# A change to a kernel

A Trainium2 kernel in raw Bass. Each change is traced through the code before it is run; then its result is given, and at the end why.

## The inputs

The reference program's inputs, by name, type and shape:

~~~text
x: float32 [8, 112, 512]
ctx_2048: float32 [8, 375, 512]
itok_BxS_0_1023: int32 [8, 112]
L0_attn_q1_w: float32 [512, 512]
L0_attn_k1_w: float32 [512, 512]
L0_attn_q2_w: float32 [512, 512]
L0_attn_k2_w: float32 [512, 512]
L0_attn_v_w: float32 [512, 512]
L0_attn_o_w: float32 [512, 512]
L0_attn_lambda_param: float32 [16]
L0_xattn_W_kvc: float32 [512, 128]
L0_xattn_W_dq: float32 [512, 192]
L0_xattn_W_uq: float32 [192, 2048]
L0_xattn_W_qr: float32 [192, 1024]
L0_xattn_W_uk: float32 [128, 2048]
L0_xattn_W_kr: float32 [128, 64]
L0_xattn_W_uv: float32 [128, 2048]
L0_xattn_W_o: float32 [2048, 512]
L0_ffn_w_gate: float32 [1408, 512]
L0_ffn_w_up: float32 [1408, 512]
L0_ffn_w_down: float32 [512, 1408]
L0_ffn_up_reorder_index: int32 [512]
L0_ffn_down_reorder_index: int32 [1408]
~~~

## The kernel

This version passes the check below. Parts that the changes do not touch are left out, as marked.

~~~python
from contextlib import ExitStack
import numpy as np
import concourse.bass as bass
from concourse import mybir
ALU = mybir.AluOpType
ACT = mybir.ActivationFunctionType
F32 = mybir.dt.float32
BF16 = mybir.dt.bfloat16
I32 = mybir.dt.int32
U32 = mybir.dt.uint32
AX = mybir.AxisListType
P = 128
B, T, D = 8, 112, 512
DC = D // P
NH, HD = 16, 32
HG = 4
NJ = NH // HG
NPROJ = 5
LK = 375
KTILES, KROWS = 3, 125
KVC, QC, ROPE, XHD = 128, 192, 64, 128
QH = QC // 2
# ... lines 23 to 27 left out
TROWS = LK + 1
# ... lines 29 to 31 left out
FCH = [(0, 512), (512, 512), (1024, 384)]
# ... lines 33 to 45 left out
class Chain:
    def __init__(self, eng, sem):
        self.eng, self.sem, self.base, self.n = eng, sem, 0, 0
# ... lines 49 to 54 left out
    def turned(self, start, steps, per):
        assert self.n == per, (self.n, per)
# ... lines 57 to 126 left out
def build(nc, a, out):
# ... lines 128 to 130 left out
    with top:
        def sem(name):
            return top.enter_context(nc.semaphore(name))
# ... lines 134 to 139 left out
        wdq = keep("wdq", [P, DC, QC])
        wqn = keep("wqn", [QH, 2, NH, XHD])
        gate_w = keep("gate_w", [P, DC, F], BF16)
        up_w = keep("up_w", [P, DC, F], BF16)
# ... lines 144 to 169 left out
        idx_out = sem("idx_out")
        idx_go = sem("idx_go")
        pool_chain = sem("pool_chain")
        count = Chain(nc.gpsimd, pool_chain)
        def fetch(pool, b, half, i):
            pool.tensor_copy(idx_b[half][:], row_idx[:, bass.ds(b * NT, NT)]).then_inc(idx_out, 1)
            pool.wait_ge(idx_out, b + 1)
            pool.sem_inc(idx_go, 1)
            for t in range(NT):
                pool.indirect_dma_start(rows_kv[half][:, t, :], None, table[:],
                                        bass.IndirectOffsetOnAxis(idx_b[half][:, t:t + 1], 0))\
                    .then_inc(rows_in[half], 16)
            pool.wait_ge(rows_in[half], 16 * NT * (i + 1))
            pool.sem_inc(idx_go, 1)
            k = rows_kv[half][:, :, KVC:KW].rearrange("p t (s r) -> p t s r", s=2)
            pool.tensor_tensor(turned[:, :, 0, :], k[:, :, 1, :], sin_q[:, :, 0, :], ALU.mult)
            count(pool.tensor_tensor(turned[:, :, 1, :], k[:, :, 0, :], sin_q[:, :, 1, :], ALU.mult))
            count(pool.tensor_tensor(k, k, cos_q[:], ALU.mult))
            pool.tensor_tensor(k, k, turned[:], ALU.add).then_inc(rows_rot, 1)
        NORM_STEPS = (range(0, B - 1), range(B - 1, B))
        def norm_variance(dve, step):
            bs = NORM_STEPS[step]
            for b in bs:
                last = dve.bn_aggr(mv[:, b, :], stats[:, b, :])
            chain(last)
            chain(dve.tensor_scalar(rstd[:, bs[0]:bs[-1] + 1], mv[:, bs[0]:bs[-1] + 1, 1], EPS, None, ALU.add))
            dve.nop().then_inc(var_set, 1)
        def norm_deviation(act, before, step):
            bs = NORM_STEPS[step]
            act.wait_ge(var_set, before + step + 1)
            act.activation(rstd[:, bs[0]:bs[-1] + 1], rstd[:, bs[0]:bs[-1] + 1], ACT.Sqrt).then_inc(std_set, 1)
        def normalise_x(dve, before, step, done=None):
            bs = NORM_STEPS[step]
            dve.wait_ge(std_set, before + step + 1)
            chain(dve.reciprocal(rstd[:, bs[0]:bs[-1] + 1], rstd[:, bs[0]:bs[-1] + 1]))
            for b in bs:
                last = dve.tensor_scalar(x_all[:, b, :], x_all[:, b, :], mv[:, b, 0:1], rstd[:, b:b + 1],
                                         ALU.subtract, ALU.mult)
                if done is not None:
                    last.then_inc(done, 1)
            if done is None:
                chain(last)
        weights = top.enter_context(ExitStack())
        w_in = weights.enter_context(nc.sbuf_tensor("w_in", [P, NPROJ, DC, D], F32))
        order = weights.enter_context(nc.sbuf_tensor("order", [P, FC], I32))
        order_c = [weights.enter_context(nc.sbuf_tensor(f"order_c{k}", [P, 1], I32)) for k in range(2)]
        EARLY = B // 2
        w_in_sem = sem("w_in_sem")
        w_out_sem = sem("w_out_sem")
        with ExitStack() as st:
            def sb(name, shape, dt=F32):
                return st.enter_context(nc.sbuf_tensor(name, shape, dt))
            def ps(name, shape, dt=F32):
                return st.enter_context(nc.psum_tensor(name, shape, dt))
            ctx_uq = sb("ctx_uq", [P, NH * QC])
            ctx_t = [ctx_uq[:, k * DC * LK:(k + 1) * DC * LK].rearrange("p (c n) -> p c n", c=DC) for k in range(2)]
            wuq_t = ctx_uq[:].rearrange("p (h n) -> p h n", h=NH)
            wuk_t = sb("wuk_t", [P, NH, KVC])
            wkvx = sb("wkvx", [P, DC, 2 * P])
            wkvc_t = sb("wkvc_t", [P, D])
            wkr2 = sb("wkr2", [P, 2 * ROPE])
            rope_k = sb("rope_k", [KROWS, KTILES, 2 * ROPE])
            key_rows = [sb(f"key_rows{k}", [KROWS, KTILES, KW]) for k in range(2)]
            rot = sb("rot", [KROWS, KTILES, 2 * ROPE])
            mean_row = [sb(f"mean_row{k}", [1, KW]) for k in range(2)]
            pieces = Pieces(sb, sem, chain, ident, "", DOWN_LO, (2 * D, F), 3)
            seg_i = sb("seg_i", [T, B * NG], I32)
            seg_k = sb("seg_k", [P, B * NT], I32)
            seg_f = sb("seg_f", [P, B * NT])
            row_c = sb("row_c", [P, 2])
            row_base = sb("row_base", [P, B * NT])
            key_ps = ps("key_ps", [P, 2, 1024])
            join_ps = ps("join_ps", [P, 2, 512])
            mean_ps = join_ps[0:1, 1, 0:KW]
            piece_ps = ps("piece_ps", [P, 2, 512])
            ctx_in = [sem(f"ctx_in{k}") for k in range(2)]
            key_mm = sem("key_mm")
            mean_mm = sem("mean_mm")
            kvc_out = sem("kvc_out")
            rope_out = sem("rope_out")
# ... lines 250 to 261 stand in the diff
                return key_ps[0:KROWS, half, 0:768].rearrange("p (k n) -> p k n", k=KTILES)
            @block.sync
            def _(sp):
                for t_, n_ in ((wkvc_t, "w_kvc_t"), (wkr2, "w_kr2")):
                    sp.dma_start(t_[:], a[n_]).then_inc(weights_in, 16)
                sp.dma_start(wkvx[:, :, 0:P], a["w_kvc"]).then_inc(weights_in, 16)
                sp.dma_start(ctx_t[0], a["ctx_t"][0]).then_inc(ctx_in[0], 16)
                for t_, n_ in ((ident, "ident"), (identb, "identb"), (off_mask, "off_mask"),
                               (rope_k, "rope_k"), (row_c, "row_c"), (row_base, "row_base"),
                               (seg_i, "seg_rows"), (seg_k, "seg_keys")):
                    sp.dma_start(t_[:], a[n_]).then_inc(consts_in, 16)
                sp.dma_start(ctx_t[1], a["ctx_t"][1]).then_inc(ctx_in[1], 16)
                def store_keys(b, half):
                    sp.wait_ge(kvc_out, b + 1)
                    sp.wait_ge(rope_out, b + 1)
                    sp.dma_start(table_rows[b, 0:LK].rearrange("(k p) n -> p k n", k=KTILES),
                                 key_rows[half][:]).then_inc(table_out[half], 16)
                def store_mean(b, half):
                    sp.wait_ge(mean_out, b + 1)
                    sp.dma_start(table_rows[b, LK:TROWS], mean_row[half][:]).then_inc(table_out[half], 16)
                def turn(b, half, first=False):
                    sp.wait_ge(key_mm, b + 1)
                    sp.dma_start(ctx_t[half], a["ctx_t"][b + 2]).then_inc(ctx_in[half], 16)
                    if not first:
                        sp.dma_start(w_in[:, bass.ds(b - 1, 1)], a["w_in"][bass.ds(b - 1, 1)]
                                     .rearrange("m p c n -> p m c n")).then_inc(w_in_sem, 16)
                    store_keys(b, half)
                    if not first:
                        store_mean(b - 1, 1 - half)
                turn(0, 0, True)
                turn(1, 1)
                with sp.Fori(1, B // 2 - 1) as i:
# ... lines 294 to 303 stand in the diff
                sp.dma_start(x_all[:], a["x"].rearrange("b t d -> t b d")).then_inc(x_in, 16)
                sp.dma_start(wdq[:], a["w_dq"]).then_inc(xwq_in, 16)
                for half in range(2):
                    sp.wait_ge(table_out[half], B // 2 * KV_DMAS)
            @block.gpsimd
            def _(pool):
                pool.memset(ones[:], 1.0).then_inc(ones_set, 1)
                pool.dma_start(order[:], a["order"]).then_inc(ord_in, 16)
                pool.wait_ge(ord_in, 16)
                pieces.gather(pool, order, order_c[0], 0, 0, GU, a)
                pool.dma_start(pieces.raw[DOWN][:], a["w_down"][0]).then_inc(pieces.raw_in[DOWN], 16)
                with pool.Fori(1, EARLY) as i:
                    pool.wait_ge(pieces.scaled, 4 * i - 2)
                    pool.sem_inc(pieces.gathers, 1)
                    pieces.gather(pool, order, order_c[0], i, i, GU, a)
                    pool.wait_ge(pieces.scaled, 4 * i)
                    pool.sem_inc(pieces.gathers, 1)
                    pool.dma_start(pieces.raw[DOWN][:], a["w_down"][i]).then_inc(pieces.raw_in[DOWN], 16)
            @block.scalar
            def _(act):
                act.sem_inc(pieces.piece_out, 2)
                act.wait_ge(join_mm, 1)
                act.activation(wkvx[:, :, P:2 * P], join_ps[:, 0, :].rearrange("p (c n) -> p c n", c=DC),
                               ACT.Copy).then_inc(join_out, 1)
                def scale_pair(b, kind):
                    for m, (at, end) in enumerate(COLS[kind]):
                        src = pieces.raw[GU][:, m * D:(m + 1) * D] if kind == GU else pieces.raw[DOWN][:, at:end]
                        pieces.scale(act, 2 * b + m, src, m, m if kind == GU else 2)
                def store_pair(b, i, kind):
                    for m, (at, end) in enumerate(COLS[kind]):
                        cols = bass.ds(i * P, P)
                        if kind == GU:
                            w, s = (gate_w, gate_s) if m == 0 else (up_w, up_s)
                            pieces.store(act, 2 * b + m, D, piece_ps[:, m, :], w[:, :, cols], s[:, cols])
                        else:
                            pieces.store(act, 2 * b + m, end - at, piece_ps[:, m, :],
                                         down_w[:, at // P:end // P, cols], down_s[:, cols] if m == 0 else None)
                def store_mean(b, half):
                    act.wait_ge(mean_mm, b + 1)
                    act.activation(mean_row[half][:], mean_ps, ACT.Copy, scale=1.0 / LK).then_inc(mean_out, 1)
                def turn(b, half, i, peeled=False):
                    scale_pair(b, half)
                    act.wait_ge(key_mm, b + 1)
                    if not peeled:
                        act.wait_ge(table_out[half], i * KV_DMAS)
                    act.activation(key_rows[half][:, :, 0:KVC], keys_of(half)[:, :, 0:KVC],
                                   ACT.Copy).then_inc(kvc_out, 1)
                    if not (peeled and half == 0):
                        store_mean(b - 1, 1 - half)
                        store_pair(b - 1, i - 1 + half, 1 - half)
                turn(0, 0, 0, True)
                turn(1, 1, 0, True)
                with act.Fori(1, B // 2) as i:
                    for half in range(2):
                        turn(2 * i + half, half, i)
                store_mean(B - 1, 1)
                store_pair(B - 1, EARLY - 1, DOWN)
                for k in range(NH // 2):
                    act.wait_ge(join_mm, k + 2)
                    act.activation(wqn[:, :, 2 * k:2 * k + 2, :],
                                   join_ps[0:QH, k % 2, :].rearrange("p (h j n) -> p j h n", h=2, j=2),
                                   ACT.Copy).then_inc(join_out, 1)
            @block.tensor
            def _(pe):
                pe.sem_inc(pieces.piece_mm, 2)
                pe.wait_ge(weights_in, 16 * 3)
                for c in range(DC):
                    mm = pe.matmul(join_ps[:, 0, c * P:(c + 1) * P], wkvc_t[:, c * P:(c + 1) * P], wkr2[:],
                                   start=True, stop=True)
                mm.then_inc(join_mm, 1)
                pe.wait_ge(join_out, 1)
                pe.wait_ge(ones_set, 1)
                def mean(b, half, first=False):
                    pe.wait_ge(kvc_out, b + 1)
                    pe.wait_ge(rope_out, b + 1)
                    if not first:
                        pe.wait_ge(mean_out, b)
                    for k in range(KTILES):
                        mm = pe.matmul(mean_ps, ones[0:KROWS, 0:1], key_rows[half][:, k, :],
                                       start=(k == 0), stop=(k == KTILES - 1))
                    mm.then_inc(mean_mm, 1)
                def turn_pair(b, kind):
                    for m, (at, end) in enumerate(COLS[kind]):
                        pe.wait_ge(pieces.piece_out, 2 * b + m + 1)
                        pieces.transpose(pe, 2 * b + m, end - at, m, piece_ps[:, m, :], identb, ones,
                                         kind == GU or m == 0)
                def turn(b, half, i, first=False):
                    pe.wait_ge(ctx_in[half], 16 * (i + 1))
                    if not (isinstance(b, int) and b < 2):
                        pe.wait_ge(rope_out, b - 1)
                    for k in range(KTILES):
                        for c in range(DC):
                            mm = pe.matmul(key_ps[0:KROWS, half, k * 256:(k + 1) * 256],
                                           ctx_t[half][:, c, k * KROWS:(k + 1) * KROWS], wkvx[:, c, :],
                                           start=(c == 0), stop=(c == DC - 1))
                    mm.then_inc(key_mm, 1)
                    if not first:
                        mean(b - 1, 1 - half, isinstance(b, int) and b == 1)
                        turn_pair(b - 1, 1 - half)
                turn(0, 0, 0, True)
                pe.wait_ge(consts_in, 16 * 8)
                turn(1, 1, 0)
                with pe.Fori(1, B // 2) as i:
                    for half in range(2):
# ... lines 408 to 418 stand in the diff
                            mm = pe.matmul(join_ps[0:QH, k % 2, n * P:(n + 1) * P],
                                           wuq_t[:, 2 * k + h, j * QH:(j + 1) * QH], wuk_t[:, 2 * k + h, :],
                                           start=True, stop=True)
                    mm.then_inc(join_mm, 1)
            @block.vector
            def _(dve):
                dve.sem_inc(pieces.quant, 2)
                def pair(b, kind, count, first=False):
                    raw = pieces.raw[kind]
                    if kind == GU:
                        dve.wait_ge(pieces.raw_in[GU], 32 * count)
                        pieces.inverse(dve, raw[:, 0:D], 0)
                        if not first:
                            pieces.round(dve, 2 * b - 1, F - DOWN_LO, 1)
                        pieces.inverse(dve, raw[:, D:2 * D], 1)
                        pieces.round(dve, 2 * b, D, 0, 0)
                    else:
                        dve.wait_ge(pieces.raw_in[DOWN], 16 * count)
                        pieces.inverse(dve, raw[:], 2, 2)
                        pieces.round(dve, 2 * b - 1, D, 1, 1)
                        pieces.round(dve, 2 * b, DOWN_LO, 0, 2)
                def rotate_keys(b, half, i, peeled=False):
                    if not peeled:
                        dve.wait_ge(table_out[half], i * KV_DMAS)
                    dve.wait_ge(kvc_out, b + 1)
                    chain(dve.tensor_tensor(rot[:], keys_of(half)[:, :, KVC:KVC + 2 * ROPE], rope_k[:], ALU.mult))
                    dve.tensor_tensor(key_rows[half][:, :, KVC:KW], rot[:, :, 0:ROPE], rot[:, :, ROPE:2 * ROPE],
                                      ALU.add).then_inc(rope_out, 1)
                dve.wait_ge(consts_in, 16 * 8)
                pair(0, GU, 1, True)
                rotate_keys(0, 0, 0, True)
                pair(1, DOWN, 1)
                rotate_keys(1, 1, 0, True)
                PER = (3 + 3 + 2 + 2) + (3 + 2 + 2) + 2
                start = chain.value
                with dve.Fori(1, B // 2) as i:
                    chain.turn(start, i - 1, PER)
                    for kind in (GU, DOWN):
                        pair(2 * i + kind, kind, i + 1)
                        rotate_keys(2 * i + kind, kind, i)
                chain.turned(start, B // 2 - 1, PER)
                pieces.round(dve, 2 * B - 1, F - DOWN_LO, 1)
                chain(dve.tensor_copy(seg_f[:], seg_k[:]))
                chain(dve.tensor_scalar(seg_f[:], seg_f[:], row_c[:, 0:1], 0.0, ALU.add, ALU.max))
                chain(dve.tensor_scalar(seg_f[:], seg_f[:], float(LK - 1), row_c[:, 1:2], ALU.min, ALU.mult))
                chain(dve.tensor_tensor(row_idx[:], seg_f[:], row_base[:], ALU.add))
                chain(dve.tensor_copy(seg_rows[:], seg_i[:]))
        with ExitStack() as st:
            def sb(name, shape, dt=F32):
                return st.enter_context(nc.sbuf_tensor(name, shape, dt))
            def ps(name, shape, dt=F32):
                return st.enter_context(nc.psum_tensor(name, shape, dt))
            w_out = sb("w_out", [P, DC, D])
            x_t = [sb(f"x_t{k}", [P, DC, T]) for k in range(2)]
            qk = [[sb(f"qk{m}{k}", [P, NJ, T]) for k in range(2)] for m in range(4)]
            v = [sb(f"v{k}", [T, D]) for k in range(2)]
            prob = [sb(f"prob{k}", [T, HG, 2, T]) for k in range(2)]
            att = [sb(f"att{k}", [T, HG, T]) for k in range(2)]
            att_t = [sb(f"att_t{k}", [T, HG, T]) for k in range(2)]
            o_t = sb("o_t", [P, NJ, T])
            lam = sb("lam", [T, NJ, HG])
            smax = sb("smax", [T, HG, 2])
            ssum = sb("ssum", [T, HG, 2])
            sinv = sb("sinv", [T, HG, 2])
            gu = Pieces(sb, sem, chain, ident, "gu_", D, (2 * D, 2 * D), 2)
            assert EARLY + B - 1 == FC
            proj_ps = ps("proj_ps", [P, 2, 512])
            score_ps = ps("score_ps", [T, HG, 512])
            att_ps = ps("att_ps", [T, 512])
            o_ps = ps("o_ps", [P, 512])
            lam_in = sem("lam_in")
            xt_in = [sem(f"xt_in{k}") for k in range(2)]
            proj_mm = sem("proj_mm")
            proj_out = sem("proj_out")
            score_mm = sem("score_mm")
            score_sub = sem("score_sub")
            prob_exp = sem("prob_exp")
            att_set = sem("att_set")
            att_turn = sem("att_turn")
            att_out = sem("att_out")
# ... lines 499 to 507 left out
            def _(sp):
# ... lines 509 to 514 left out
                with sp.Fori(1, B // 2) as i:
# ... lines 516 to 520 left out
            def _(pool):
                for half in range(2):
                    gu.gather(pool, order, order_c[half], EARLY + half, half, half, a)
                with pool.Fori(1, (B - 2) // 2) as i:
# ... lines 525 to 535 left out
            def _(pe):
                def project(b, half, i, m, bank):
                    if m == 0:
                        pe.wait_ge(xt_in[half], 16 * (i + 1))
                    if m == V:
                        for c in range(DC):
                            mm = pe.matmul(proj_ps[0:T, bank, :], x_t[half][:, c, :], w_in[:, V, c, :],
                                           start=(c == 0), stop=(c == DC - 1))
                    else:
                        for j in range(NJ):
                            for c in range(DC):
                                mm = pe.matmul(proj_ps[:, bank, j * T:(j + 1) * T],
                                               w_in[:, m, c, j * P:(j + 1) * P], x_t[half][:, c, :],
                                               start=(c == 0), stop=(c == DC - 1))
# ... lines 550 to 589 left out
                def batch(b, half, i, first=False, last=False):
                    def ahead(m, bank):
                        if not last:
                            project(b + 1, 1 - half, i + half, m, bank)
                    scores(b, half, 0, first)
                    if not first:
                        turn(b - 1, 2)
                    project(b, half, i, V, 0)
                    if not (first or last):
                        pe.wait_ge(gu.piece_out, 2 * b + 1)
                    ahead(0, 1)
                    if not first:
                        heads_out(b - 1, 1 - half, 2)
                    scores(b, half, 1)
                    if not first:
                        turn(b - 1, 3)
                    pe.wait_ge(proj_out, projected(b, V))
                    ahead(1, 0)
                    if not first:
                        if last:
                            pe.wait_ge(gu.piece_out, 2 * b + 1)
                        else:
                            pe.wait_ge(proj_out, projected(b + 1, 0))
                        piece(2 * b - 1, 1)
                        heads_out(b - 1, 1 - half, 3)
                    scores(b, half, 2)
                    turn(b, 0, first)
                    if not last:
                        pe.wait_ge(proj_out, projected(b + 1, 1))
                    if not first:
                        join_heads(b - 1)
                        if not last:
                            pe.wait_ge(gu.piece_out, 2 * b + 2)
                    ahead(2, 1)
                    heads_out(b, half, 0, first)
                    scores(b, half, 3)
                    turn(b, 1)
                    if not first:
                        pe.wait_ge(y_out, b)
                    ahead(3, 0)
                    if not last:
                        pe.wait_ge(proj_out, projected(b + 1, 2))
                        piece(2 * b, 0)
                    heads_out(b, half, 1)
# ... lines 634 to 642 left out
                with pe.Fori(1, B // 2 - 1) as i:
# ... lines 644 to 652 left out
            def _(act):
# ... lines 654 to 676 left out
                def batch(b, half, first=False, last=False):
                    def ahead(m, bank):
                        if not last:
                            store(b + 1, 1 - half, m, bank)
                    if not first:
                        store_att(b - 1, 2)
                    exp(b, 0)
                    store(b, half, V, 0)
                    ahead(0, 1)
                    if not first:
                        store_att(b - 1, 3)
                    exp(b, 1)
                    if not last:
                        scale_piece(b, half, 0)
                    ahead(1, 0)
                    if not first:
                        store_piece(b - 1, 1, up_w, up_s)
                        store_heads(b - 1)
                    store_att(b, 0)
                    exp(b, 2)
                    ahead(2, 1)
                    store_att(b, 1)
                    exp(b, 3)
                    ahead(3, 0)
                    if not last:
                        scale_piece(b, half, 1)
                        store_piece(b, 0, gate_w, gate_s)
# ... lines 704 to 708 left out
                with act.Fori(1, B // 2 - 1) as i:
# ... lines 710 to 719 left out
            def _(dve):
# ... lines 721 to 744 left out
                def batch(b, half, i, first=False, last=False):
                    shift(b, 0)
                    if not first:
                        combine(b - 1, 3)
                    if not last:
                        inverse(b, half, i, 0)
                    shift(b, 1)
                    combine(b, 0)
                    if not last:
                        gu.round(dve, 2 * b, D, 0, 0)
                    shift(b, 2)
                    combine(b, 1)
                    if not first:
                        add_y(b - 1)
                    if last:
                        norm_variance(dve, 0)
                    else:
                        inverse(b, half, i, 1)
                    shift(b, 3)
                    combine(b, 2)
                    if not last:
                        gu.round(dve, 2 * b + 1, D, 1, 1)
# ... lines 767 to 773 left out
                with dve.Fori(1, B // 2 - 1) as i:
# ... lines 775 to 790 left out
        xq_t = keep("xq_t", [P, B, DC, T], BF16)
        xq_s = keep("xq_s", [T, B])
        with ExitStack() as st:
# ... lines 794 to 797 left out
            wvo = sb("wvo", [P, NH, D])
            wuv_t = sb("wuv_t", [P, NH, KVC])
            wqr = sb("wqr", [QH, 2, NH * ROPE])
            q_all = sb("q_all", [P, 2, T, NH])
            k_t = sb("k_t", [P, 2, NG * GK])
            x_b = sb("x_b", [T, D])
            xb_t = sb("xb_t", [P, DC, T])
# ... lines 805 to 809 left out
            oc_t = sb("oc_t", [P, NG, GQ, NH])
# ... lines 811 to 846 left out
            assert len(START) % RING == 0 and len(TURN) % RING == 0
# ... lines 848 to 858 left out
            def last_user(b, m):
                back, n = 0, m - RING
                while True:
# ... lines 862 to 868 left out
                    else:
                        assert back == 0
# ... lines 871 to 878 left out
            def _(pool):
# ... lines 880 to 884 left out
                with pool.Fori(1, B // 2) as i:
# ... lines 886 to 895 left out
            def _(pe):
# ... lines 897 to 905 left out
                def turn_x(b, m, batch, direct=False):
# ... lines 907 to 910 left out
                    for c in range(DC):
                        mm = pe.transpose(r[:, c * T:(c + 1) * T], x[:, c * P:(c + 1) * P], ident[0:T, 0:T])
                    mm.then_inc(fill, 1)
                def make_qc(b, m):
                    r = bank(b, m)
                    stored(b, m - 1)
                    for j in range(2):
                        for c in range(DC):
                            mm = pe.matmul(r[0:QH, j * T:(j + 1) * T], wdq[:, c, j * QH:(j + 1) * QH], xb_t[:, c, :],
                                           start=(c == 0), stop=(c == DC - 1))
# ... lines 921 to 976 left out
                def join_heads(b):
# ... lines 978 to 980 left out
                    for h in range(NH):
                        mm = pe.matmul(r[0:T, :], oc[:, :, h], wvo[:, h, :], start=(h == 0), stop=(h == NH - 1))
                    mm.then_inc(fill, 1)
                def turn_rounded_x(b, m, batch):
                    r = bank(b, m)
                    pe.wait_ge(xq_set, batch + 1)
                    for c in range(DC):
# ... lines 988 to 1012 left out
                for h in range(NH):
# ... lines 1014 to 1017 left out
                pe.wait_ge(vo_out, NH)
                turn(0, 0)
                turn(1, 1)
                with pe.Fori(1, LOOPED // 2) as i:
# ... lines 1022 to 1034 left out
            def _(act):
# ... lines 1036 to 1041 left out
                def store_x(b, m):
                    store(b, m, xb_t[:], width=DC * T, u=DC)
# ... lines 1044 to 1071 left out
                def store_rounded_x(b, m, batch):
                    act.wait_ge(fill, filled(b, m))
                    src = ring[:, m % RING, :].bitcast(BF16)[:, 0:DC * P].rearrange("p (c t) -> p c t", c=DC)
# ... lines 1075 to 1083 left out
                for h in range(NH):
                    act.wait_ge(vo_mm, h + 1)
                    act.activation(wvo[:, h, :], s_ps[:, (h % 2) * 512:(h % 2 + 1) * 512], ACT.Copy).then_inc(vo_out, 1)
                with act.Fori(0, LOOPED) as b:
# ... lines 1088 to 1111 left out
            def _(dve):
# ... lines 1113 to 1119 left out
                def window(b):
# ... lines 1121 to 1124 left out
                    chain(dve.scalar_tensor_tensor(outside[:], mask[:], float(LK - 1), outside[:], ALU.is_gt, ALU.max))
# ... lines 1126 to 1164 left out
                    chain(magic_add(dve, xy, xmag))
                    magic_sub(dve, xq[:], xy, xmag).then_inc(xq_set, 1)
                chain(dve.tensor_scalar(windowed[:], seg_rows[:], 0.0, None, ALU.is_ge))
                chain(dve.scalar_tensor_tensor(windowed[:], seg_rows[:], float(LK - 1 + SPAN - 1), windowed[:],
                                               ALU.is_le, ALU.mult))
                dve.wait_ge(pads_set, 2)
                window(0)
                rotary_queries(-1, AHEAD0 + 6)
                shift(0)
                window(1)
                normalise(0)
                rotary_queries(-1, AHEAD1 + 7)
                start = chain.value
                PER = 2 + 4 + 2 + 1 + 8 + 2
                with dve.Fori(0, LOOPED) as b:
                    chain.turn(start, b, PER)
                    shift(b + 1)
                    window(b + 2)
                    normalise(b + 1)
                    add_y(b)
                    normalise_and_round(b)
                    rotary_queries(b, QR)
                chain.turned(start, LOOPED, PER)
                shift(B - 1)
                normalise(B - 1)
                add_y(B - 2)
                normalise_and_round(B - 2)
                add_y(B - 1)
                normalise_and_round(B - 1, last=True)
        if STOP == 2:
            dump(nc, x_all, out)
            return
        with ExitStack() as st:
            def sb(name, shape, dt=F32):
                return st.enter_context(nc.sbuf_tensor(name, shape, dt))
            def ps(name, shape, dt=F32):
                return st.enter_context(nc.psum_tensor(name, shape, dt))
            gate = sb("gate", [T, 2, 512])
            upv = sb("upv", [T, 2, 512])
            hid = [sb(f"hid{k}", [T, F]) for k in range(2)]
            hy = sb("hy", [T, F])
            hmag = sb("hmag", [T, F])
            hq = sb("hq", [T, F], BF16)
            hq_t = sb("hq_t", [P, FC, T], BF16)
            ysum = sb("ysum", [T, D])
            xs_b = [sb(f"xs_b{k}", [T, 1]) for k in range(2)]
            hs = [sb(f"hs{k}", [T, 4]) for k in range(2)]
            gu_ps = ps("gu_ps", [T, 2, 2, 512])
            ht_ps = ps("ht_ps", [P, 2048], BF16)
            y3_ps = ps("y3_ps", [T, 512])
            gu_mm = sem("gu_mm")
            gu_out = sem("gu_out")
            gate_set = sem("gate_set")
            silu_out = sem("silu_out")
            hid_go = sem("hid_go")
            hid_set = sem("hid_set")
            hinv_set = sem("hinv_set")
            h_scaled = sem("h_scaled")
            hq_set = sem("hq_set")
            ht_mm = sem("ht_mm")
            ht_out = sem("ht_out")
            y3_mm = sem("y3_mm")
            y3_out = sem("y3_out")
            normed = sem("normed")
            stored = sem("stored")
            NCH = len(FCH)
            block = st.enter_context(nc.Block())
            @block.sync
            def _(sp):
                for b in range(B):
                    sp.wait_ge(normed, b + 1)
                    sp.dma_start(out[b], x_all[:, b, :]).then_inc(stored, 16)
                sp.wait_ge(stored, 16 * B)
            @block.tensor
            def _(pe):
                def gate_up(b, half, n):
                    at, width = FCH[n]
                    pe.wait_ge(gu_out, NCH * b + n + 1)
                    for m, w in enumerate((gate_w, up_w)):
                        for c in range(DC):
# ... lines 1245 to 1257 stand in the diff
                    for c in range(FC):
                        mm = pe.matmul(y3_ps[:], hq_t[:, c, :], down_w[:, c, :], start=(c == 0), stop=(c == FC - 1))
# ... lines 1260 to 1273 stand in the diff
                    g = gate[:, (NCH * half + n) % 2, 0:FCH[n][1]]
                    act.wait_ge(gate_set, NCH * b + n + 1)
                    act.activation(g, g, ACT.Silu).then_inc(silu_out, 1)
                def batch(b, half, last=False):
                    act.wait_ge(hinv_set, b + 1)
                    act.activation(hmag[:], hid[half][:], ACT.Copy, scale=hs[half][:, 3:4])
                    act.activation(hy[:], hid[half][:], ACT.Copy, scale=hs[half][:, 2:3]).then_inc(h_scaled, 1)
                    if not last:
                        for n in range(NCH):
                            silu(b + 1, 1 - half, n)
                    act.wait_ge(ht_mm, b + 1)
                    act.activation(hq_t[:], ht_ps[:, 0:FC * P].rearrange("p (c t) -> p c t", c=FC)[:, :, 0:T],
                                   ACT.Copy).then_inc(ht_out, 1)
                act.sem_inc(h_scaled, 2)
                for n in range(NCH):
                    silu(0, 0, n)
                with act.Fori(0, B // 2 - 1) as i:
                    for half in range(2):
                        batch(2 * i + half, half)
                batch(B - 2, 0)
                batch(B - 1, 1, True)
                norm_deviation(act, 2 + B, 0)
                norm_deviation(act, 2 + B, 1)
            @block.gpsimd
            def _(pool):
                def hidden(b, half, n):
                    at, width = FCH[n]
                    k = (NCH * half + n) % 2
                    if n == 0:
                        pool.wait_ge(h_scaled, b + 1)
                    pool.wait_ge(silu_out, NCH * b + n + 1)
                    pool.wait_ge(gu_out, NCH * b + n + 3)
                    pool.sem_inc(hid_go, 1)
                    pool.tensor_tensor(hid[half][:, at:at + width], gate[:, k, 0:width], upv[:, k, 0:width],
                                       ALU.mult).then_inc(hid_set, 1)
                pool.sem_inc(hid_set, 2)
                with pool.Fori(0, B // 2) as i:
                    for half in range(2):
                        for n in range(NCH):
                            hidden(2 * i + half, half, n)
            @block.vector
            def _(dve):
                def scales(b, half):
                    s, at = hs[half], FCH[-1][0]
                    dve.wait_ge(hid_set, NCH * b + NCH + 1)
                    dve.tensor_reduce(s[:, 0:1], hid[half][:, 0:at], AX.X, ALU.max, apply_absolute_value=True)
                    dve.wait_ge(hid_set, NCH * b + NCH + 2)
                    chain(dve.tensor_reduce(s[:, 1:2], hid[half][:, at:F], AX.X, ALU.max, apply_absolute_value=True))
                    chain(dve.tensor_scalar(s[:, 1:2], s[:, 1:2], s[:, 0:1], 1.0 / FP8_MAX, ALU.max, ALU.mult))
                    chain(dve.reciprocal(s[:, 2:3], s[:, 1:2]))
                    dve.tensor_scalar(s[:, 3:4], s[:, 2:3], 2.0 ** 20, None, ALU.mult).then_inc(hinv_set, 1)
                def round_to(q, y, mag, signal):
                    chain(magic_bits(dve, mag[:].bitcast(U32)))
                    chain(magic_add(dve, y[:], mag[:]))
                    magic_sub(dve, q[:], y[:], mag[:]).then_inc(signal, 1)
                def gated(b, half, n):
                    at, width = FCH[n]
                    k = (NCH * half + n) % 2
                    if n == 0:
                        chain(dve.tensor_copy(xs_b[half][:], xq_s[:, bass.ds(b, 1)]))
                    dve.wait_ge(gu_mm, NCH * b + n + 1)
                    dve.wait_ge(hid_set, NCH * b + n + 1)
                    dve.scalar_tensor_tensor(gate[:, k, 0:width], gu_ps[:, k, 0, 0:width], xs_b[half][:, 0:1],
                                             gate_s[:, at:at + width], ALU.mult, ALU.mult).then_inc(gate_set, 1)
                    dve.scalar_tensor_tensor(upv[:, k, 0:width], gu_ps[:, k, 1, 0:width], xs_b[half][:, 0:1],
                                             up_s[:, at:at + width], ALU.mult, ALU.mult).then_inc(gu_out, 1)
                def add_y(b, half):
                    dve.wait_ge(y3_mm, b + 1)
                    chain(dve.scalar_tensor_tensor(ysum[:], y3_ps[:], hs[half][:, 1:2], down_s[:], ALU.mult, ALU.mult))
                    dve.nop().then_inc(y3_out, 1)
                    x = x_all[:, b, :]
                    chain(dve.tensor_tensor(x, x, ysum[:], ALU.add))
                    chain(dve.bn_stats(stats[:, b, :], x))
                def batch(b, half, first=False, last=False):
                    gated(b, half, 2)
                    scales(b, half)
                    if not last:
                        gated(b + 1, 1 - half, 0)
                        gated(b + 1, 1 - half, 1)
                    if not first:
                        add_y(b - 1, 1 - half)
                    dve.wait_ge(h_scaled, b + 3)
                    round_to(hq, hy, hmag, hq_set)
# ... lines 1357 to 1364 left out
                with dve.Fori(1, B // 2 - 1) as i:
# ... lines 1366 to 1376 left out
def rope_tables():
    half = ROPE // 2
    inv_freq = (np.float32(1.0) / np.float32(10000.0) ** (np.arange(half, dtype=np.float32) / np.float32(half)))
    ang = np.arange(LK, dtype=np.float32)[:, None] * inv_freq.astype(np.float32)
    c, s = np.cos(ang), np.sin(ang)
    return np.concatenate([c, c, -s, s], axis=1).astype(np.float32)
def kernel(x, ctx_2048, itok_BxS_0_1023, L0_attn_q1_w, L0_attn_k1_w, L0_attn_q2_w, L0_attn_k2_w, L0_attn_v_w,
# ... lines 1384 to 1401 left out
    query = np.arange(T) // NH
# ... lines 1403 to 1405 left out
    base = np.arange(B)[None, :] * TROWS + np.where(in_span, 0, LK)[:, None]
    base = np.repeat(np.concatenate([base, base]), NT, axis=1).astype(np.float32)
    groups = seg.reshape(B, NG, GQ)
    seg_rows = np.repeat(groups.transpose(2, 0, 1).reshape(GQ, B * NG), NH, axis=0)
# ... lines 1410 to 1414 left out
    arrays = {
        "x": x,
        "x_t": x.reshape(B, T, DC, P).transpose(0, 3, 2, 1),
# ... lines 1418 to 1421 left out
        "ctx_t": ctx.reshape(B, LK, DC, P).transpose(0, 3, 2, 1),
# ... lines 1423 to 1425 left out
        "w_uq_t": uq.reshape(QC, NH, XHD).transpose(2, 1, 0), "w_uk_t": uk.reshape(KVC, NH, XHD).transpose(2, 1, 0),
        "w_qr": qr.reshape(2, QH, NH * ROPE).transpose(1, 0, 2), "cos_q": cos_q, "sin_q": sin_q,
        "w_uv_t": uv.reshape(KVC, NH, XHD).transpose(2, 1, 0), "w_o": rows(np.asarray(L0_xattn_W_o)),
        "w_gate": np.asarray(L0_ffn_w_gate), "w_up": np.asarray(L0_ffn_w_up),
        "w_down": np.asarray(L0_ffn_w_down).reshape(DC, P, F),
# ... lines 1431 to 1444 left out
~~~

## The check

Each version is built for the chip and then run in the instruction-level simulator with its race detector on. The run must end, and the outputs must be finite and agree with the reference within bounds. A version can fail by a data race, a semaphore race, a deadlock, NaN or inf, wrong values, a read of memory that it has not written, or a refusal by the build. The simulator fills memory that was never written with NaN and refuses most reads of bytes that still belong to an earlier tile.

## Change 1, to the kernel above

~~~diff
--- before.py
+++ after.py
@@ -250,12 +250,15 @@
             mean_out = sem("mean_out")
             table_out = [sem(f"table_out{k}") for k in range(2)]
             wuq_in = sem("wuq_in")
+            wuq_rest_in = sem("wuq_rest_in")
             join_mm = sem("join_mm")
             join_out = sem("join_out")
             ones_set = sem("ones_set")
             ord_in = sem("ord_in")
             block = st.enter_context(nc.Block())
             KV_DMAS = 2 * 16
+            UQ_FIRST = 6
+            assert UQ_FIRST * QC <= DC * LK
             GU, DOWN = 0, 1
             COLS = (((0, D), (0, D)), DOWN_COLS)
             def keys_of(half):
@@ -294,10 +297,12 @@
                     for half in range(2):
                         turn(2 * i + half, half)
                 sp.dma_start(wuk_t[:], a["w_uk_t"]).then_inc(wuq_in, 16)
+                sp.wait_ge(key_mm, B - 1)
+                sp.dma_start(wuq_t[:, 0:UQ_FIRST], a["w_uq_t"][:, 0:UQ_FIRST]).then_inc(wuq_in, 16)
                 store_keys(B - 2, 0)
                 store_mean(B - 3, 1)
                 sp.wait_ge(key_mm, B)
-                sp.dma_start(wuq_t, a["w_uq_t"]).then_inc(wuq_in, 16)
+                sp.dma_start(wuq_t[:, UQ_FIRST:NH], a["w_uq_t"][:, UQ_FIRST:NH]).then_inc(wuq_rest_in, 16)
                 store_mean(B - 2, 0)
                 store_keys(B - 1, 1)
                 store_mean(B - 1, 1)
@@ -408,11 +413,13 @@
                         turn(2 * i + half, half, i)
                 mean(B - 1, 1)
                 turn_pair(B - 1, DOWN)
-                pe.wait_ge(wuq_in, 32)
+                pe.wait_ge(wuq_in, 2 * 16)
                 pe.wait_ge(mean_out, B)
                 for k in range(NH // 2):
                     if k > 0:
                         pe.wait_ge(join_out, k)
+                    if k == UQ_FIRST // 2:
+                        pe.wait_ge(wuq_rest_in, 16)
                     for h in range(2):
                         for j in range(2):
                             n = 2 * h + j
@@ -1245,13 +1252,12 @@
                             mm = pe.matmul(gu_ps[:, (NCH * half + n) % 2, m, 0:width], xq_t[:, b, c, :],
                                            w[:, c, at:at + width], start=(c == 0), stop=(c == DC - 1))
                     mm.then_inc(gu_mm, 1)
-                def batch(b, half, ahead=True):
+                def batch(b, half, ahead=NCH):
                     pe.wait_ge(hq_set, b + 1)
                     for c in range(FC):
                         mm = pe.transpose(ht_ps[:, c * P:c * P + T], hq[:, c * P:(c + 1) * P], identb[0:T, 0:T])
                     mm.then_inc(ht_mm, 1)
                     if ahead:
-                        gate_up(b + 2, half, 0)
                         gate_up(b + 2, half, 1)
                     pe.wait_ge(ht_out, b + 1)
                     pe.wait_ge(y3_out, b + 1)
@@ -1260,14 +1266,17 @@
                     mm.then_inc(y3_mm, 1)
                     if ahead:
                         gate_up(b + 2, half, 2)
-                for b in range(2):
-                    for n in range(NCH):
-                        gate_up(b, b, n)
-                with pe.Fori(0, B // 2 - 1) as i:
+                    if ahead == NCH:
+                        gate_up(b + 3, 1 - half, 0)
+                for b, n in ((0, 0), (0, 1), (0, 2), (1, 0), (1, 1), (1, 2), (2, 0)):
+                    gate_up(b, b % 2, n)
+                with pe.Fori(0, B // 2 - 2) as i:
                     for half in range(2):
                         batch(2 * i + half, half)
-                batch(B - 2, 0, False)
-                batch(B - 1, 1, False)
+                batch(B - 4, 0)
+                batch(B - 3, 1, NCH - 1)
+                batch(B - 2, 0, 0)
+                batch(B - 1, 1, 0)
             @block.scalar
             def _(act):
                 def silu(b, half, n):
~~~

### Trace

1. Hunks in order.
- H1: adds the semaphore `wuq_rest_in`, the constant `UQ_FIRST = 6` and an assert.
- H2 (SP): the one DMA of `wuq_t` becomes two. Heads 0 to 5 go after `key_mm >= B - 1` on `wuq_in`. Heads 6 to 15 go after `key_mm >= B` on `wuq_rest_in`.
- H3 (PE): `wuq_in` is still awaited at 32, and `wuq_rest_in` at 16 is awaited when k == 3. Touches `ctx_uq` and `join_ps`.
- H4 (last block, PE): `gate_up(b + 2, half, 0)` leaves `batch`; `ahead` becomes a count.
- H5: `gate_up(b + 3, 1 - half, 0)` goes at the end of `batch`. The prologue gains (2, 0), the loop becomes `Fori(0, B // 2 - 2)`, and four tail calls follow. Touches `gu_ps`, `gu_mm` and `gu_out`.

2. Bytes of the first part. `ctx_t[0]` is columns 0 to 1499 of `ctx_uq` (DC*LK = 4*375), and `ctx_t[1]` is 1500 to 2999. Heads 0 to 5 are columns 0 to 1151, so the assert 1152 <= 1500 holds and the DMA lies inside `ctx_t[0]`. Could PE still read those bytes? `key_mm` rises once per `turn` at its last key matmul, so 7 means that the key matmuls of turns 0 to 6 are done. Turn 6 is the last with half 0, and turn 7 reads `ctx_t[1]` only. The Trainium skill's TensorE page says matmuls start and complete in program order, so the increment covers the earlier ones.

3. Could a context load still be writing there? SP loads `a["ctx_t"][b + 2]` in turns 0 to 5, so the last load of `ctx_t[0]` is batch 6. PE turn 6 waits `ctx_in[0] >= 16 * 4` before its matmuls, so `key_mm` 7 follows that landing. No load of a batch 8 exists, since the loop covers i = 1, 2.

4. Second part: columns 1152 to 3071 overlap the tail of `ctx_t[0]` and all of `ctx_t[1]`. `sp.wait_ge(key_mm, B)` stands in front of it, so the key matmuls of all eight turns are done. The two parts are disjoint at column 1152, so their landing order is immaterial.

5. Semaphore counts. `wuq_in` receives 16 from `wuk_t` and 16 from heads 0 to 5. The DMA page warns that an intermediate value says nothing when two DMAs share a semaphore; here the wait is for 32, the full total, so both have landed. `wuq_rest_in` has a single DMA of 16, and the wait is 16. Had heads 6 to 15 stayed on `wuq_in`, 32 would have been ambiguous; the separate name avoids that.

6. Reads. The join at k uses heads 2k and 2k+1. k = 0, 1, 2 reads heads 0 to 5. k = 3 starts with head 6, and `if k == UQ_FIRST // 2` waits there, before its matmuls. k = 4 to 7 follow on the same queue. Source and target shapes are both [128, 6, 192], then [128, 10, 192]; `w_uq_t` is laid out as (XHD, NH, QC).

7. Does the earlier wait on SP create a cycle? Behind it now stand `store_keys(6, 0)` and `store_mean(5, 1)`. Reaching `key_mm` 7 needs PE turn 6: `ctx_in[0]` 64 (issued in SP turn 4) and `rope_out >= 5` (key 4). Before it comes turn 5's `mean(4)` and `turn_pair(4)`. Rotating keys 4 needs `table_out[0] >= 64`, which is batches 0 and 2, with mean 2 stored in SP turn 3. Mean 5 is stored in the tail and is needed for `table_out[1] >= 96` at batch 7, by ACT and DVE, after key_mm 7. Not needed for turn 6's matmuls, so no cycle. `key_mm` 8 needs PE turn 7: it waits `rope_out >= 6`, and turn 6's `mean(5)`, `turn_pair(5)` come first; none waits on the tail of SP.

8. The gate_up sequence. Let g = 3b + n. Prologue: g = 0 to 6. Batch 0: (2,1), (2,2), (3,0), which is g = 7, 8, 9. Batch 1: 10, 11, 12. Loop i = 0, 1 covers b = 0 to 3, ending with (5,1), (5,2), (6,0), g = 18. `batch(4, 0)`: 19, 20, 21. `batch(5, 1, 2)`: (7,1), (7,2), g = 22, 23, and `ahead == NCH` is false. Batches 6 and 7 issue none. That is 24 in ascending order, so DVE's wait `gu_mm >= NCH * b + n + 1` still names the right chunk. Parity: b + 3 with `1 - half` matches for b = 0 (batch 3, half 1) and b = 1 (batch 4, half 0).

9. PSUM reuse. The slot is (3*half + n) % 2, equal to g % 2. The wait is `gu_out >= g + 1`. Pool's wait `NCH * b + n + 3` after gated(g) implies a start of 2, though that increment is among lines left out. So gate_up(g) needs gated(g - 2), the former reader of that slot, finished. The wait sits inside `gate_up` and moves with the call. g = 6 therefore waits for gated(4), (1,1).

10. Deadlock in the prologue? DVE `batch(0)` runs gated(0,2), scales, gated(1,0), gated(1,1), then waits `h_scaled` and rounds. gated(4) needs gu_mm 5 and `hid_set` 5, which is hidden(0,2). All of it precedes `hq_set` and needs no PE batch. PE then waits hq_set 1, which follows on DVE.

11. Deadlock at a middle trip, b = 2? gate_up(5,0), g = 15, needs gated(4,1), g = 13, in DVE batch 3 ahead of `add_y(2)`. gated(13) needs gu_mm 14: gate_up(4,1) was issued early in PE batch 2. It also needs hidden(11), (3,2), from silu(3,2), which ACT batch 2 does before its `ht_mm` wait. `hidden` (3,0) needs h_scaled 4, ACT batch 1. Earlier in DVE batch 3, gated(12) needs gate_up(4,0), issued at the end of PE batch 1. `add_y(2)` waits y3_mm 3, issued before gate_up(5,0). The chain moves.

12. Within PE batch b, gate_up(b+2, 1) needs gated(b+1, 2), at the head of DVE batch b+1. DVE batch b waits on y3 of b-1 only, already issued, so this is open. y3 of b waits `y3_out >= b + 1`, the add of b-1, in DVE batch b.

13. Did the removed call order anything else? `hq` is rewritten only after `add_y(b - 1)` has seen y3_mm, which follows the transposes. `ht_ps` is protected by `ht_out`, `hq_t` by `ht_mm` with PE order, and `y3_ps` by `y3_out`. None rested on gate_up(b+2,0). Banks: `gu_ps` 4, `ht_ps` 2, `y3_ps` 1, unchanged. `xq_t` and the weights come from finished blocks.

14. Last trips: gate_up(7,2), g = 23, needs gated(21), (7,0), in DVE batch 6, which comes before `add_y(5)`; y3 of 5 is already issued, and (7,0) was issued in PE batch 4. Batches 6 and 7 then have only transposes and y3. DVE batch 7 consumes g = 23.

15. Weighing. One more semaphore joins a total that cannot be counted from the printed lines. The riskiest new access is the DMA of heads 0 to 5 over `ctx_t[0]` while turn 7 may run; `sp.wait_ge(key_mm, B - 1)` with 1152 <= 1500 closes it. No fault was found in either part, so the forecast is that the version passes.

Verdict before the run: it passes the check (chance of passing: 95 in 100).

### Result

The version passed the check.

## Why change 1 passed

A near version failed with a semaphore race:

~~~text
SemaphoreRace: PE (I-576) waits for semaphore $134 wuq_in >= 32, which can be met by SP (I-157) (incremented it to 16), SP (I-159) (incremented it to 32) and also by SP (I-159) (incremented it to 32), SP (I-166) (incremented it to 48): on hardware the wait may pass after either.
~~~

From that version to this one:

~~~diff
--- before.py
+++ after.py
@@ -251,4 +251,5 @@
             table_out = [sem(f"table_out{k}") for k in range(2)]
             wuq_in = sem("wuq_in")
+            wuq_rest_in = sem("wuq_rest_in")
             join_mm = sem("join_mm")
             join_out = sem("join_out")
@@ -302,5 +303,5 @@
                 store_mean(B - 3, 1)
                 sp.wait_ge(key_mm, B)
-                sp.dma_start(wuq_t[:, UQ_FIRST:NH], a["w_uq_t"][:, UQ_FIRST:NH]).then_inc(wuq_in, 16)
+                sp.dma_start(wuq_t[:, UQ_FIRST:NH], a["w_uq_t"][:, UQ_FIRST:NH]).then_inc(wuq_rest_in, 16)
                 store_mean(B - 2, 0)
                 store_keys(B - 1, 1)
@@ -419,5 +420,5 @@
                         pe.wait_ge(join_out, k)
                     if k == UQ_FIRST // 2:
-                        pe.wait_ge(wuq_in, 3 * 16)
+                        pe.wait_ge(wuq_rest_in, 16)
                     for h in range(2):
                         for j in range(2):
~~~

The first risk is the weight load, now split in two. `pe.wait_ge(wuq_in, 2 * 16)` must mean that `wuk_t` and heads 0 to 5 have landed. It does, because only those two DMAs increment `wuq_in`, 16 each, so 32 is its full total. Heads 6 to 15 signal `wuq_rest_in`, which is awaited at 16 when k == 3, before head 6 is read.

The near version put all three DMAs on `wuq_in`. Its message shows totals of 16, 32 and 48, and says that I-159 and I-166 can also meet the wait for 32. These are likely the loads of heads 0 to 5 and 6 to 15, with I-157 likely `wuk_t`; the message gives only ids. `pe.wait_ge(wuq_in, 3 * 16)` at k == 3 came too late to protect k = 0 to 2. The deciding rule is in the message and in the Trainium skill's DMA page: DMAs in flight that share a semaphore can fill each other's count.

The early overwrite is safe too: 6 * 192 = 1152 columns fit in the 1500 of `ctx_t[0]`, whose last reader is turn 6, and `sp.wait_ge(key_mm, B - 1)` follows it. In the last block, `gate_up` still issues chunks 0 to 23 in order, each behind its own `gu_out` wait.

The trace in hindsight. The forecast was right. Step 5 decided it: 32 is the full total of `wuq_in`, and with the rest on the same name "32 would have been ambiguous", which is what the near run reports. Recounted: columns 1152 against 1500, `key_mm` 7 after turn 6, `ctx_in[0]` 64, chunks 0 to 23, and the `gu_out` condition g + 1. Step 9 rests on an unseen start of 2 for `gu_out`, which it says; step 12 rests on an unseen start of `y3_out`, which it does not say. The pass settles the doubts about deadlock in steps 7, 10, 11, 12 and 14, in the simulator, and the one about the semaphore total in step 15. Behaviour on a chip: not run.

To carry over. When a DMA is split so that part can be used early, check that each wait asks for the full total of every DMA on its semaphore that is ordered neither after the wait nor after the increments that the wait counts; a later part that is ordered after neither needs such an order or its own semaphore. Check also that each part overwrites only bytes whose last reader its own wait covers.
